# Edge phase: mask prefetch moved one block behind the index and query loads, and the guard on the gathered key/value slots moved from the sync queue to the gather queue

A Trainium2 kernel in raw Bass, reviewed for correctness before it was run.

## The reference

~~~python
import numpy as np
import jax
import jax.numpy as jnp
def _softmax(x, axis=-1):
    return jax.nn.softmax(x, axis=axis)
def _gelu(x):
    return jax.nn.gelu(x, approximate=True)
def _silu(x):
    return jax.nn.silu(x)
def _sigmoid(x):
    return jax.nn.sigmoid(x)
def _layernorm(x, axis=-1, eps=1e-05):
    m = jnp.mean(x, axis=axis, keepdims=True)
    v = jnp.var(x, axis=axis, keepdims=True)
    return (x - m) / jnp.sqrt(v + eps)
def _scatter_add(tgt, idx, src, axis=0):
    return tgt.at[idx].add(src)
def _segment_sum(src, seg, n):
    return jax.ops.segment_sum(src, seg, n)
kernel_name = 'mk_gnn_ffn_d1_gnn_r8_314423'
def setup_inputs(seed: int=0):
    np.random.seed(seed)
    _w = jnp.asarray
    def _rec_inputs():
        import jax
        import jax.numpy as jnp
        _gk = jax.random.key(seed)
        x = -0.0003713 + 1 * jax.random.normal(jax.random.fold_in(_gk, 1), (6250, 256), jnp.float32)
        _s = jax.random.randint(jax.random.fold_in(_gk, 2), (50000,), 0, 6250, jnp.int32)
        _d = jax.random.randint(jax.random.fold_in(_gk, 3), (50000,), 0, 6250, jnp.int32)
        _loop = jnp.arange(6250, dtype=jnp.int32)
        src = jnp.concatenate([_s, _d, _loop])
        dst = jnp.concatenate([_d, _s, _loop])
        _o = jnp.argsort(dst, stable=True)
        src = src[_o]
        dst = dst[_o]
        return (x, src, dst)
    x, src, dst = _rec_inputs()
    def _L0_gnn_setup():
        import jax, jax.numpy as jnp
        import numpy as np
        H, C, D = (4, 16, 256)
        HC = H * C
        N_NODES, N_EDGES = (6250, 200000)
        def _lin_params(key, out_dim, in_dim):
            k1, k2 = jax.random.split(key)
            s = 1.0 / np.sqrt(in_dim).astype(np.float32)
            W = jax.random.uniform(k1, (out_dim, in_dim), minval=-s, maxval=s, dtype=jnp.float32)
            b = jax.random.uniform(k2, (out_dim,), minval=-s, maxval=s, dtype=jnp.float32)
            return (W, b)
        def _transformer_conv(x, edge_index, Wq, bq, Wk, bk, Wv, bv, Ws, bs):
            N = x.shape[0]
            src, dst = (edge_index[0], edge_index[1])
            q = (x @ Wq.T + bq).reshape(N, H, C)
            k = (x @ Wk.T + bk).reshape(N, H, C)
            v = (x @ Wv.T + bv).reshape(N, H, C)
            logits = (q[dst] * k[src]).sum(-1) * (1.0 / np.sqrt(C).astype(np.float32))
            m = jax.ops.segment_max(logits, dst, num_segments=N)
            e = jnp.exp(logits - m[dst])
            denom = jax.ops.segment_sum(e, dst, num_segments=N)
            alpha = e / (denom[dst] + 1e-16)
            msg = v[src] * alpha[..., None]
            out = jax.ops.segment_sum(msg, dst, num_segments=N).reshape(N, HC)
            return out + x @ Ws.T + bs
        key = jax.random.key(seed)
        ks = jax.random.split(key, 12)
        x = jax.random.normal(ks[0], (N_NODES, D), dtype=jnp.float32)
        edge_index = jax.random.randint(ks[1], (2, N_EDGES), 0, N_NODES, dtype=jnp.int32)
        Wq1, bq1 = _lin_params(ks[2], HC, D)
        Wk1, bk1 = _lin_params(ks[3], HC, D)
        Wv1, bv1 = _lin_params(ks[4], HC, D)
        Ws1, bs1 = _lin_params(ks[5], HC, D)
        Wq2, bq2 = _lin_params(ks[6], HC, HC)
        Wk2, bk2 = _lin_params(ks[7], HC, HC)
        Wv2, bv2 = _lin_params(ks[8], HC, HC)
        Ws2, bs2 = _lin_params(ks[9], HC, HC)
        Wo, bo = _lin_params(ks[10], D, HC)
        return dict(x=x, edge_index=edge_index, Wq1=Wq1, bq1=bq1, Wk1=Wk1, bk1=bk1, Wv1=Wv1, bv1=bv1, Ws1=Ws1, bs1=bs1, Wq2=Wq2, bq2=bq2, Wk2=Wk2, bk2=bk2, Wv2=Wv2, bv2=bv2, Ws2=Ws2, bs2=bs2, Wo=Wo, bo=bo)
    _L0_gnn_all = _L0_gnn_setup()
    _L0_gnn_in = {k: v for k, v in _L0_gnn_all.items() if k in ('Wq1', 'bq1', 'Wk1', 'bk1', 'Wv1', 'bv1', 'Ws1', 'bs1', 'Wq2', 'bq2', 'Wk2', 'bk2', 'Wv2', 'bv2', 'Ws2', 'bs2', 'Wo', 'bo')}
    del _L0_gnn_all
    def _L0_ffn_setup():
        import jax, jax.numpy as jnp
        import numpy as np
        BN_EPS = 0.001
        def _bn(h, g, b, m, v):
            return g * (h - m) * jax.lax.rsqrt(v + BN_EPS) + b
        key = jax.random.key(seed)
        ks = jax.random.split(key, 8)
        B, F, Df = (256, 64, 256)
        E, H, D = (8, 256, 256)
        s1 = 1.0 / np.sqrt(Df)
        s2 = 1.0 / np.sqrt(H)
        return {'x': jax.random.normal(ks[0], (B, F, Df), jnp.float32), 'Wr': jax.random.normal(ks[1], (Df, E), jnp.float32) * s1, 'br': jnp.zeros((E,), jnp.float32), 'W1': jax.random.normal(ks[2], (E, Df, H), jnp.float32) * s1, 'b1': jnp.zeros((E, H), jnp.float32), 'g1': jnp.ones((E, H), jnp.float32), 'be1': jnp.zeros((E, H), jnp.float32), 'm1': jnp.zeros((E, H), jnp.float32), 'v1': jnp.ones((E, H), jnp.float32), 'W2': jax.random.normal(ks[3], (E, H, H), jnp.float32) * s2, 'b2': jnp.zeros((E, H), jnp.float32), 'g2': jnp.ones((E, H), jnp.float32), 'be2': jnp.zeros((E, H), jnp.float32), 'm2': jnp.zeros((E, H), jnp.float32), 'v2': jnp.ones((E, H), jnp.float32), 'Wo': jax.random.normal(ks[4], (E, H, D), jnp.float32) * s2, 'bo': jnp.zeros((E, D), jnp.float32)}
    _L0_ffn_all = _L0_ffn_setup()
    _L0_ffn_in = {k: v for k, v in _L0_ffn_all.items() if k in ('Wr', 'br', 'W1', 'b1', 'g1', 'be1', 'm1', 'v1', 'W2', 'b2', 'g2', 'be2', 'm2', 'v2', 'Wo', 'bo')}
    del _L0_ffn_all
    return {'x': x, 'src': src, 'dst': dst, 'L0_gnn_Wq1': _L0_gnn_in['Wq1'], 'L0_gnn_bq1': _L0_gnn_in['bq1'], 'L0_gnn_Wk1': _L0_gnn_in['Wk1'], 'L0_gnn_bk1': _L0_gnn_in['bk1'], 'L0_gnn_Wv1': _L0_gnn_in['Wv1'], 'L0_gnn_bv1': _L0_gnn_in['bv1'], 'L0_gnn_Ws1': _L0_gnn_in['Ws1'], 'L0_gnn_bs1': _L0_gnn_in['bs1'], 'L0_gnn_Wq2': _L0_gnn_in['Wq2'], 'L0_gnn_bq2': _L0_gnn_in['bq2'], 'L0_gnn_Wk2': _L0_gnn_in['Wk2'], 'L0_gnn_bk2': _L0_gnn_in['bk2'], 'L0_gnn_Wv2': _L0_gnn_in['Wv2'], 'L0_gnn_bv2': _L0_gnn_in['bv2'], 'L0_gnn_Ws2': _L0_gnn_in['Ws2'], 'L0_gnn_bs2': _L0_gnn_in['bs2'], 'L0_gnn_Wo': _L0_gnn_in['Wo'], 'L0_gnn_bo': _L0_gnn_in['bo'], 'L0_ffn_Wr': _L0_ffn_in['Wr'], 'L0_ffn_br': _L0_ffn_in['br'], 'L0_ffn_W1': _L0_ffn_in['W1'], 'L0_ffn_b1': _L0_ffn_in['b1'], 'L0_ffn_g1': _L0_ffn_in['g1'], 'L0_ffn_be1': _L0_ffn_in['be1'], 'L0_ffn_m1': _L0_ffn_in['m1'], 'L0_ffn_v1': _L0_ffn_in['v1'], 'L0_ffn_W2': _L0_ffn_in['W2'], 'L0_ffn_b2': _L0_ffn_in['b2'], 'L0_ffn_g2': _L0_ffn_in['g2'], 'L0_ffn_be2': _L0_ffn_in['be2'], 'L0_ffn_m2': _L0_ffn_in['m2'], 'L0_ffn_v2': _L0_ffn_in['v2'], 'L0_ffn_Wo': _L0_ffn_in['Wo'], 'L0_ffn_bo': _L0_ffn_in['bo']}
def reference(x, src, dst, L0_gnn_Wq1, L0_gnn_bq1, L0_gnn_Wk1, L0_gnn_bk1, L0_gnn_Wv1, L0_gnn_bv1, L0_gnn_Ws1, L0_gnn_bs1, L0_gnn_Wq2, L0_gnn_bq2, L0_gnn_Wk2, L0_gnn_bk2, L0_gnn_Wv2, L0_gnn_bv2, L0_gnn_Ws2, L0_gnn_bs2, L0_gnn_Wo, L0_gnn_bo, L0_ffn_Wr, L0_ffn_br, L0_ffn_W1, L0_ffn_b1, L0_ffn_g1, L0_ffn_be1, L0_ffn_m1, L0_ffn_v1, L0_ffn_W2, L0_ffn_b2, L0_ffn_g2, L0_ffn_be2, L0_ffn_m2, L0_ffn_v2, L0_ffn_Wo, L0_ffn_bo):
    import jax
    import jax.numpy as jnp
    def _L0_gnn_ref(x, edge_index, Wq1, bq1, Wk1, bk1, Wv1, bv1, Ws1, bs1, Wq2, bq2, Wk2, bk2, Wv2, bv2, Ws2, bs2, Wo, bo):
        import jax, jax.numpy as jnp
        import numpy as np
        H, C, D = (4, 16, 256)
        HC = H * C
        N_NODES, N_EDGES = (6250, 200000)
        def _lin_params(key, out_dim, in_dim):
            k1, k2 = jax.random.split(key)
            s = 1.0 / np.sqrt(in_dim).astype(np.float32)
            W = jax.random.uniform(k1, (out_dim, in_dim), minval=-s, maxval=s, dtype=jnp.float32)
            b = jax.random.uniform(k2, (out_dim,), minval=-s, maxval=s, dtype=jnp.float32)
            return (W, b)
        def _transformer_conv(x, edge_index, Wq, bq, Wk, bk, Wv, bv, Ws, bs):
            N = x.shape[0]
            src, dst = (edge_index[0], edge_index[1])
            q = (x @ Wq.T + bq).reshape(N, H, C)
            k = (x @ Wk.T + bk).reshape(N, H, C)
            v = (x @ Wv.T + bv).reshape(N, H, C)
            logits = (q[dst] * k[src]).sum(-1) * (1.0 / np.sqrt(C).astype(np.float32))
            m = jax.ops.segment_max(logits, dst, num_segments=N)
            e = jnp.exp(logits - m[dst])
            denom = jax.ops.segment_sum(e, dst, num_segments=N)
            alpha = e / (denom[dst] + 1e-16)
            msg = v[src] * alpha[..., None]
            out = jax.ops.segment_sum(msg, dst, num_segments=N).reshape(N, HC)
            return out + x @ Ws.T + bs
        h = jax.nn.relu(_transformer_conv(x, edge_index, Wq1, bq1, Wk1, bk1, Wv1, bv1, Ws1, bs1))
        h = jax.nn.relu(_transformer_conv(h, edge_index, Wq2, bq2, Wk2, bk2, Wv2, bv2, Ws2, bs2))
        return jax.nn.sigmoid(h @ Wo.T + bo)
    def _L0_ffn_ref(x, Wr, br, W1, b1, g1, be1, m1, v1, W2, b2, g2, be2, m2, v2, Wo, bo):
        import jax, jax.numpy as jnp
        import numpy as np
        BN_EPS = 0.001
        def _bn(h, g, b, m, v):
            return g * (h - m) * jax.lax.rsqrt(v + BN_EPS) + b
        feat = jnp.mean(x, axis=0)
        w = jax.nn.softmax(feat @ Wr + br, axis=-1)
        h = jnp.einsum('bfd,edh->bfeh', x, W1) + b1
        h = jax.nn.relu(_bn(h, g1, be1, m1, v1))
        h = jnp.einsum('bfeh,ehk->bfek', h, W2) + b2
        h = jax.nn.relu(_bn(h, g2, be2, m2, v2))
        y = jnp.einsum('bfeh,ehd->bfed', h, Wo) + bo
        return jnp.einsum('bfed,fe->bfd', y, w)
    edge_index = jnp.stack([src, dst])
    x = x + _L0_gnn_ref(_layernorm(x, axis=-1), edge_index, L0_gnn_Wq1, L0_gnn_bq1, L0_gnn_Wk1, L0_gnn_bk1, L0_gnn_Wv1, L0_gnn_bv1, L0_gnn_Ws1, L0_gnn_bs1, L0_gnn_Wq2, L0_gnn_bq2, L0_gnn_Wk2, L0_gnn_bk2, L0_gnn_Wv2, L0_gnn_bv2, L0_gnn_Ws2, L0_gnn_bs2, L0_gnn_Wo, L0_gnn_bo)
    x = x + _L0_ffn_ref(_layernorm(x, axis=-1)[None], L0_ffn_Wr, L0_ffn_br, L0_ffn_W1, L0_ffn_b1, L0_ffn_g1, L0_ffn_be1, L0_ffn_m1, L0_ffn_v1, L0_ffn_W2, L0_ffn_b2, L0_ffn_g2, L0_ffn_be2, L0_ffn_m2, L0_ffn_v2, L0_ffn_Wo, L0_ffn_bo)[0]
    return x
_drawn_inputs = setup_inputs
def setup_inputs(seed=0):
    import zlib
    import numpy as np
    out = dict(_drawn_inputs(seed))
    spreads = {'L0_ffn_br': (0.0, 0.269),
     'L0_ffn_b1': (0.0, 0.357),
     'L0_ffn_g1': (1.0, 0.2),
     'L0_ffn_be1': (0.0, 0.364),
     'L0_ffn_m1': (0.0, 0.357),
     'L0_ffn_v1': (1.0, 0.6),
     'L0_ffn_b2': (0.0, 0.1),
     'L0_ffn_g2': (1.0, 0.2),
     'L0_ffn_be2': (0.0, 0.1),
     'L0_ffn_m2': (0.0, 0.1),
     'L0_ffn_v2': (1.0, 0.6),
     'L0_ffn_bo': (0.0, 0.1)}
    factors = {'L0_gnn_Wq1': 8.0,
     'L0_gnn_bq1': 8.0,
     'L0_gnn_Wk1': 8.0,
     'L0_gnn_bk1': 8.0,
     'L0_gnn_Wv1': 8.0,
     'L0_gnn_bv1': 8.0,
     'L0_gnn_Ws1': 3.428,
     'L0_gnn_bs1': 8.0,
     'L0_gnn_Wq2': 8.0,
     'L0_gnn_bq2': 8.0,
     'L0_gnn_Wk2': 8.0,
     'L0_gnn_bk2': 8.0,
     'L0_gnn_Wv2': 4.583,
     'L0_gnn_bv2': 8.0,
     'L0_gnn_Ws2': 2.886,
     'L0_gnn_bs2': 8.0,
     'L0_gnn_bo': 3.532}
    for name, (base, spread) in spreads.items():
        noise = np.random.default_rng([zlib.crc32(name.encode()), seed]).standard_normal(out[name].shape)
        drawn = base * np.exp(spread * noise) if base else spread * noise
        out[name] = jnp.asarray(drawn.astype(out[name].dtype))
    for name, factor in factors.items():
        out[name] = (out[name] * factor).astype(out[name].dtype)
    return out
~~~

## The kernel before

This version passed the check below.

Parts that the change does not touch are left out, as marked.

~~~python
from contextlib import ExitStack
import numpy as np
import concourse.bass as bass
from concourse import mybir
F32 = mybir.dt.float32
F32R = mybir.dt.float32r
BF16 = mybir.dt.bfloat16
I32 = mybir.dt.int32
ALU = mybir.AluOpType
ACT = mybir.ActivationFunctionType
AX = mybir.AxisListType
ts = bass.ts
P = 128
N, E, D = 6250, 106250, 256
HEADS, CH = 4, 16
HC = HEADS * CH
EXPERTS, HID = 8, 256
EXPERT_LAYERS = ("W1", "W2", "Wo")
KC = D // P
LN_EPS, BN_EPS, DEN_EPS = 1e-5, 1e-3, 1e-16
NT = -(-N // P)
NP = NT * P
GROUP = 7
NG = NT // GROUP
assert NG * GROUP == NT
STREAMS = 2
STEP = 512
TPB = STEP // P
UNROLL = 4
BLOCKS = -(-E // (STREAMS * STEP * UNROLL)) * UNROLL
STEPS = BLOCKS // UNROLL
HALF = BLOCKS * STEP
EP = STREAMS * HALF
ROW = HC + 2 * HEADS
DEN, MAX = HC, HC + HEADS
SROWS, SCOLS = 425, 250
assert SROWS * SCOLS == E
NEG = -3.0e38
SKIP = float(1 << 22)
Q0, K0, S0 = 0, HC, 3 * HC
PROJ = 4 * HC
HTOK = GROUP * P // 2
GTOK = GROUP * P
assert STEPS - 2 == len(EXPERT_LAYERS) * EXPERTS
def each_group(eng, body):
    body(0)
    with eng.Fori(1, NG) as g:
        body(g)
def wait_past(eng, done, count):
    if not isinstance(count, int) or count >= 1:
        eng.wait_ge(done, count)
class Steps:
# ... lines 53 to 58 left out
def build(nc, d):
    kv_t = nc.dram_tensor("kv_table", [NP, 2 * HC], F32, kind="Internal").ap()
    q_t = nc.dram_tensor("q_table", [NP, HC], F32, kind="Internal").ap()
    qz_t = nc.dram_tensor("q_at_starts", [EP, HC], F32, kind="Internal").ap()
    sum_t = nc.dram_tensor("running_sums", [EP, ROW], F32, kind="Internal").ap()
    mask_t = nc.dram_tensor("masks", [STREAMS, BLOCKS, 2 * STEP], BF16, kind="Internal").ap()
    qz_blocks = qz_t.rearrange("(b j p s) c -> b p j (s c)", j=TPB, p=P, s=STREAMS)
    sum_blocks = sum_t.rearrange("(b j p s) c -> b p j (s c)", j=TPB, p=P, s=STREAMS)
    kv_nodes = kv_t.rearrange("(i p) c -> p i c", p=P)
    q_nodes = q_t.rearrange("(i p) c -> p i c", p=P)
    with ExitStack() as whole:
        def keep(name, shape, dt=F32):
            return whole.enter_context(nc.sbuf_tensor(name, shape, dt))
        first = whole.enter_context(ExitStack())
        identity = keep("identity", [P, P])
        head_sum = keep("head_sum", [P, P])
        pick = keep("pick", [P, STREAMS * HEADS])
        start_row = keep("start_row", [P, NT], I32)
        end_row = keep("end_row", [P, NT], I32)
# ... lines 78 to 83 left out
        proj = first.enter_context(nc.sbuf_tensor("proj", [P, NT, PROJ], F32))
# ... lines 85 to 111 left out
        with ExitStack() as phase:
            def sb(name, shape, dt=F32):
                return phase.enter_context(nc.sbuf_tensor(name, shape, dt))
            def pb(name):
                return phase.enter_context(nc.psum_tensor(name, [P, 512], F32))
            def sem(name):
                return whole.enter_context(nc.semaphore(name))
            FILLS = 16
# ... lines 120 to 142 left out
            zeros = sb("zeros", [P, EP * HC // P // 32])
            dst_b = sb("dst_b", [BLOCKS, STREAMS, STEP], I32)
            prev_b = sb("prev_b", [BLOCKS, STREAMS, STEP], I32)
            mask_b = sb("mask_b", [BLOCKS, STREAMS, 2, STEP], BF16)
            w1t = sb("w1t", [P, KC, PROJ])
            b1 = sb("b1", [P, PROJ])
# ... lines 149 to 171 left out
            def _(sp):
                sp.dma_start(samples_i[:, :], d["samples"].partition_broadcast(P)).then_inc(samples_in, 16)
                sp.dma_start(dst_b[:, :, :], d["dst"].rearrange("(s b c) -> b s c", s=STREAMS, c=STEP)).then_inc(edges_in, 16)
                sp.dma_start(prev_b[:, :, :], d["prev"].rearrange("(s b c) -> b s c", s=STREAMS, c=STEP)).then_inc(edges_in, 16)
                sp.dma_start(x_sb[:, :, :], d["x"].rearrange("(i p) c -> p i c", p=P)).then_inc(x_in, 16)
                sp.dma_start(w1t[:, :, :], d["proj1_w"].rearrange("(k p) c -> p k c", p=P)).then_inc(w_in, 16)
                sp.dma_start(b1[:, :], d["proj1_b"].partition_broadcast(P)).then_inc(w_in, 16)
                sp.dma_start(cut_ix[:, :], d["cut"]).then_inc(cut_in, 16)
                sp.wait_ge(zeroed, 1)
                for m in range(FILLS):
                    if m >= 2:
                        sp.wait_ge(filled[m % 2], 16 * (m // 2))
                    if m == 2:
                        sp.wait_ge(masks_made, 1)
                        for s in range(STREAMS):
                            sp.dma_start(mask_t[s], mask_b[:, s, :, :].rearrange("b m c -> b (m c)")).then_inc(masks_out, 16)
                    sp.dma_start(fill[m], zeros[:, :].unsqueeze(1).to_broadcast([P, 32 // FILLS, EP * HC // P // 32])).then_inc(filled[m % 2], 16)
                store_tables(sp, projected, GROUP, stored)
                sp.wait_ge(masks_out, 16 * STREAMS)
            @block.gpsimd
            def _(pool):
# ... lines 193 to 202 left out
                pool.affine_select(out=pick[:, :], in_=pick[:, :], compare_op=ALU.not_equal, fill=1.0,
                                   base=0, pattern=[[-CH, STREAMS * HEADS]], channel_multiplier=1).then_inc(constants, 1)
                blocks = head_sum[:, :].rearrange("p (j c) -> p j c", c=CH)
                pool.affine_select(out=blocks, in_=blocks, compare_op=ALU.is_ge, fill=0.0, base=0,
# ... lines 207 to 261 left out
            def _(pe):
                pe.wait_ge(constants, 5)
                pe.wait_ge(w_in, 32)
                def group(g):
                    for k in range(GROUP + 1):
                        if k < GROUP:
                            t = GROUP * g + k
                            pe.wait_ge(xhat_ready, t + 1)
                            pe.wait_ge(xT_ready, t if k == 0 else t - 1)
                            for c in range(KC):
                                ins = pe.transpose(psT[k % 2][:, P * c:P * (c + 1)], xh[:, k % 2, P * c:P * (c + 1)], identity[:, :])
                            ins.then_inc(turned, 1)
                        if k >= 1:
                            u, t = k - 1, GROUP * g + k - 1
                            pe.wait_ge(xT_ready, t + 1)
                            before = 4 if u >= 4 else GROUP - 4 if u < 3 else GROUP
                            wait_past(pe, projected, t - before + 1)
                            for c in range(KC):
                                ins = pe.matmul(psP[u % 4][:, 0:PROJ], xT[:, u % 2, c, :], w1t[:, c, :],
                                                start=(c == 0), stop=(c == KC - 1))
                            ins.then_inc(product, 1)
                each_group(pe, group)
                pe.wait_ge(started, 1)
                pe.matmul(psN[:, 0:NT], shift[:, :], start[:, 0:NT], start=True, stop=False)
                pe.matmul(psN[:, 0:NT], wrap[:, :], start[:, 1:NT + 1], start=False, stop=True).then_inc(shifted, 1)
            @block.vector
            def _(dve):
                dve.memset(eps[:, :], LN_EPS).then_inc(eps_set, 1)
                step = Steps(dve, dve_step)
                dve.wait_ge(numbered, 1)
                step(dve.tensor_copy(node[:, :], node_i[:, :]))
                dve.wait_ge(samples_in, 16)
                step(dve.tensor_copy(samples[:, :], samples_i[:, :]))
                step(dve.tensor_scalar(half_less[:, :], node[:, :], -0.5, None, ALU.add))
                dve.sem_inc(samples_ready, 1)
                dve.wait_ge(edges_in, 32)
                step(dve.tensor_tensor(mask_b[:, :, 0, :], dst_b[:, :, :], prev_b[:, :, :], ALU.is_equal))
                step(dve.memset(mask_b[0:1, 1, 0, 0:1], 0.0))
                step(dve.tensor_scalar(mask_b[:, :, 1, :], mask_b[:, :, 0, :], -NEG, NEG, ALU.mult, ALU.add))
                dve.sem_inc(masks_made, 1)
                dve.wait_ge(x_in, 16)
                with dve.Fori(0, NG) as g:
                    for u in range(GROUP):
                        ins = dve.bn_stats(stat[:, ts(GROUP * g + u, 1), :].rearrange("p i c -> p (i c)"), x_sb[:, GROUP * g + u, :])
                    ins.then_inc(stats_done, 1)
                dve.wait_ge(stats_done, NG)
                step_norm = Steps(dve, stats_done, NG)
                layer_norm_moments(step_norm, mv[:, :, 0], mv[:, :, 1], stat)
                dve.sem_inc(aggregated, 1)
                dve.wait_ge(rooted, 1)
                step_norm(dve.reciprocal(rstd[:, :], rstd[:, :]))
                step_norm(dve.scalar_tensor_tensor(mean_less[:, :], mv[:, :, 0], -1.0, rstd[:, :], ALU.mult, ALU.mult))
                dve.sem_inc(normed, 1)
                dve.wait_ge(w_in, 32)
                with dve.Fori(0, NG) as g:
                    for k in range(GROUP):
                        t = GROUP * g + k
                        dve.wait_ge(product, t + 1)
                        dve.tensor_tensor(proj[:, t, :], psP[k % 4][:, 0:PROJ], b1[:, :], ALU.add).then_inc(projected, 1)
                    of = ts(g, GROUP)
                    step_row = Steps(dve, row_step, 2 * g)
                    dve.wait_ge(chunks, g + 1)
                    step_row(dve.tensor_tensor(below[:, :, :], chunk[:, of, :],
                                               node[:, of].unsqueeze(2).to_broadcast([P, GROUP, SCOLS]), ALU.is_lt))
                    step_row(dve.tensor_reduce(found[:, of], below[:, :, :], AX.X, ALU.add))
                step(dve.memset(start[:, NT:NT + 1], float(E)))
                step(dve.scalar_tensor_tensor(start[:, 0:NT], chunk_no[:, :], float(SCOLS), found[:, :], ALU.mult, ALU.add))
                dve.sem_inc(started, 1)
                dve.wait_ge(shifted, 1)
                step(dve.tensor_copy(nxt[:, :], psN[:, 0:NT]))
                first = start[:, 0:NT]
                step(dve.tensor_tensor(present[:, :], nxt[:, :], first, ALU.is_gt))
                step(dve.tensor_scalar(t0[:, :], first, float(HALF), 1.0 - 2 * HALF, ALU.is_ge, ALU.mult))
                step(dve.scalar_tensor_tensor(t0[:, :], first, 2.0, t0[:, :], ALU.mult, ALU.add))
                step(dve.tensor_scalar(t1[:, :], present[:, :], -SKIP, SKIP, ALU.mult, ALU.add))
                step(dve.tensor_tensor(start_row[:, :], t0[:, :], t1[:, :], ALU.add))
                dve.sem_inc(rows_ready, 1)
                step(dve.tensor_scalar(t0[:, :], first, float(HALF), None, ALU.is_lt))
                step(dve.scalar_tensor_tensor(t0[:, :], nxt[:, :], float(HALF), t0[:, :], ALU.is_gt, ALU.mult))
                step(dve.tensor_scalar(span_bias[:, :], t0[:, :], -NEG, NEG, ALU.mult, ALU.add))
                step(dve.tensor_scalar(nxt[:, :], nxt[:, :], -1.0, 0.0, ALU.add, ALU.max))
                step(dve.tensor_scalar(t0[:, :], nxt[:, :], float(HALF), 1.0 - 2 * HALF, ALU.is_ge, ALU.mult))
                step(dve.scalar_tensor_tensor(end_row[:, :], nxt[:, :], 2.0, t0[:, :], ALU.mult, ALU.add))
        def edge_sem(name):
            return whole.enter_context(nc.semaphore(name))
        ix_in = [edge_sem(f"ix_in{u}") for u in range(UNROLL)]
        kv_in = [edge_sem(f"kv_in{u}") for u in range(UNROLL)]
        q_in = [edge_sem(f"q_in{u}") for u in range(UNROLL)]
        mask_in = [edge_sem(f"mask_in{u}") for u in range(UNROLL)]
        rows_out = [edge_sem(f"rows_out{i}") for i in range(2)]
        cleared, kq_turned, v_turned, out_turned = (edge_sem(n) for n in ("cleared", "kq_turned", "v_turned", "out_turned"))
        q_held, kq_ready, logits_ready, carried, top_ready = (edge_sem(n) for n in (
            "q_held", "kq_ready", "logits_ready", "carried", "top_ready"))
        grown, gaps_ready, ex_ready, weighted, v_summed, d_summed, copied, gathering = (edge_sem(n) for n in (
            "grown", "gaps_ready", "ex_ready", "weighted", "v_summed", "d_summed", "copied", "gathering"))
        w_in, w_high, w_parted = (edge_sem(n) for n in ("expert_w_in", "expert_w_high", "expert_w_parted"))
        def edge_phase(layer):
            with ExitStack() as phase:
                def sb(name, shape, dt=F32):
                    return phase.enter_context(nc.sbuf_tensor(f"{name}_{layer}", shape, dt))
                def pb(name):
                    return phase.enter_context(nc.psum_tensor(f"{name}_{layer}", [P, STEP], F32))
                U = UNROLL
                ix = sb("ix", [P, U, TPB * STREAMS], I32)
                kv = sb("kv", [P, U, TPB, STREAMS * 2 * HC])
                qz = sb("qz", [P, U, TPB, STREAMS * HC])
                mask = sb("mask", [P, U, 2, STEP], BF16)
                held_q = sb("held_q", [P, 2, STEP])
                kq = sb("kq", [P, 2, STEP])
                top = sb("top", [P, U, 1 + STEP])
                gap = sb("gap", [P, 2, 2, STEP])
                ex = sb("ex", [P, 2, 2, STEP])
                wv = sb("wv", [P, 2, STEP])
                run_v = sb("run_v", [P, U, STEP])
                run_d = sb("run_d", [P, U, STEP])
                rows = sb("rows", [P, 2, TPB, STREAMS, ROW])
                if layer == 1:
                    w_raw = sb("w_raw", [P, KC * HID])
                kT = [pb(f"kT{i}") for i in range(2)]
                qT = [pb(f"qT{i}") for i in range(2)]
                vT, logit, outT = pb("vT"), pb("logit"), pb("outT")
                restT = pb("restT")[:, 0:2 * TPB * STREAMS * HEADS].rearrange("p (m j h) -> p m j h", m=2, j=TPB)
                block = phase.enter_context(nc.Block())
                past = STEPS * layer
                peeled = 2
                def each_step(eng, body):
                    for i in range(past, past + peeled):
                        body(i)
                    with eng.Fori(past + peeled, past + STEPS) as i:
                        body(i)
                def each_block(eng, stages, before=None, after=None):
                    def body(i):
                        if before and layer == 1 and not isinstance(i, int):
                            before(i - past - peeled)
                        blocks(i)
                        if after and layer == 1 and not isinstance(i, int):
                            after(i - past - peeled)
                    def blocks(i):
                        for u in range(U):
                            for lag, stage in enumerate(stages):
                                b = U * i + u - lag
                                if not isinstance(i, int) or b >= U * past:
                                    stage(b, (u - lag) % U, i if u >= lag else i - 1)
                    each_step(eng, body)
                    for late in range(1, len(stages)):
                        for lag in range(late, len(stages)):
                            b = U * (past + STEPS) + late - 1 - lag
                            stages[lag](b, b % U, b // U)
                @block.sync
                def _(sp):
                    def body(i):
                        for u in range(U):
                            b = U * i + u
                            wait_past(sp, kq_turned, b - U + 1)
                            wait_past(sp, gaps_ready, b - U + 1)
                            wait_past(sp, v_turned, b - U + 1)
                            sp.dma_start(ix[:, u, :], d["src"][b - BLOCKS * layer]).then_inc(ix_in[u], 16)
                            sp.dma_start(qz[:, u, :, :], qz_blocks[b - BLOCKS * layer]).then_inc(q_in[u], 16)
                            for s in range(STREAMS):
                                sp.dma_start(mask[HC * s:HC * (s + 1), u, :, :].rearrange("p m c -> p (m c)"),
                                             mask_t[s, b - BLOCKS * layer].partition_broadcast(HC)).then_inc(mask_in[u], 16)
                    def with_weights(i):
                        body(i)
                        if layer == 1 and not isinstance(i, int):
                            n = i - past - peeled
                            sp.wait_ge(w_parted, n + 1)
                            sp.dma_start(w_raw[:, :], d["expert_w"][n]).then_inc(w_in, 16)
                    each_step(sp, with_weights)
                @block.gpsimd
                def _(pool):
                    def body(i):
                        for u in range(U):
                            pool.wait_ge(ix_in[u], 16 * i + 16)
                            pool.sem_inc(gathering, 1)
                            for j in range(TPB):
                                for s in range(STREAMS):
                                    n = STREAMS * j + s
                                    pool.indirect_dma_start(kv[:, u, j, 2 * HC * s:2 * HC * (s + 1)], None, kv_t,
                                                            bass.IndirectOffsetOnAxis(ix[:, u, n:n + 1], 0),
                                                            bounds_check=NP - 1, oob_is_err=False).then_inc(kv_in[u], 16)
                    each_step(pool, body)
                @block.tensor
                def _(pe):
                    def turn_kq(b, u, i):
                        pe.wait_ge(kv_in[u], 16 * TPB * STREAMS * (i + 1))
                        pe.wait_ge(q_in[u], 16 * i + 16)
                        wait_past(pe, kq_ready, b - 1)
                        for j in range(TPB):
                            pe.transpose(kT[u % 2][:, P * j:P * (j + 1)], kv[:, u, j, 0::2], identity[:, :])
                            ins = pe.transpose(qT[u % 2][:, P * j:P * (j + 1)], qz[:, u, j, :], identity[:, :])
                        ins.then_inc(kq_turned, 1)
                    def logits(b, u, i):
                        pe.wait_ge(kq_ready, b + 1)
                        wait_past(pe, gaps_ready, b)
                        pe.matmul(logit[:, :], head_sum[:, :], kq[:, u % 2, :], start=True, stop=True)\
                            .then_inc(logits_ready, 1)
                    def turn_v(b, u, i):
                        wait_past(pe, weighted, b)
                        for j in range(TPB):
                            ins = pe.transpose(vT[:, P * j:P * (j + 1)], kv[:, u, j, 1::2], identity[:, :])
                        ins.then_inc(v_turned, 1)
                    def turn_results(b, u, i):
                        pe.wait_ge(v_summed, b + 1)
                        pe.wait_ge(d_summed, b + 1)
                        wait_past(pe, copied, 3 * b)
                        for j in range(TPB):
                            of = slice(P * j, P * (j + 1))
                            pe.transpose(outT[:, of], run_v[:, u, of], identity[:, :])
                            pe.matmul(restT[:, 0, j, :], run_d[:, u, of], pick[:, :], start=True, stop=True)
                            ins = pe.matmul(restT[:, 1, j, :], top[:, u, 1 + P * j:1 + P * (j + 1)], pick[:, :],
                                            start=True, stop=True)
                        ins.then_inc(out_turned, 1)
                    each_block(pe, [turn_kq, logits, turn_v, turn_results])
                @block.vector
                def _(dve):
                    dve.memset(held_q[:, 1, STEP - 1:STEP], 0.0).then_inc(cleared, 1)
                    dve.memset(top[:, U - 1, STEP:STEP + 1], 0.0).then_inc(cleared, 1)
                    dve.memset(run_v[:, U - 1, STEP - 1:STEP], 0.0).then_inc(cleared, 1)
                    dve.memset(run_d[:, U - 1, STEP - 1:STEP], 0.0).then_inc(cleared, 1)
                    dve.wait_ge(cleared, 4 * layer + 4)
                    if layer == 1:
                        dve.sem_inc(w_parted, 1)
                    def part_low(n):
                        dve.wait_ge(w_high, n + 1)
                        dve.tensor_tensor(w_lo[:, n, :], w_raw[:, :], w_hi[:, n, :].bitcast(F32),
                                          ALU.subtract).then_inc(w_parted, 1)
                    def hold_q(b, u, i):
                        h = u % 2
                        dve.wait_ge(kq_turned, b + 1)
                        dve.wait_ge(mask_in[u], 32 * i + 32)
                        wait_past(dve, q_held, b)
                        dve.tensor_tensor_scan(held_q[:, h, :], mask[:, u, 0, :], qT[h][:, :],
                                               held_q[:, 1 - h, STEP - 1:STEP], ALU.mult, ALU.add).then_inc(q_held, 1)
                        dve.wait_ge(q_held, b + 1)
                        wait_past(dve, logits_ready, b - 1)
                        dve.tensor_tensor(kq[:, h, :], kT[h][:, :], held_q[:, h, :], ALU.mult).then_inc(kq_ready, 1)
                    def maximum(b, u, i):
                        h = u % 2
                        before, now = top[:, u, 0:STEP], top[:, u, 1:1 + STEP]
                        last = top[:, (u - 1) % U, STEP:STEP + 1]
                        wait_past(dve, top_ready, b)
                        wait_past(dve, out_turned, b - U + 1)
                        dve.tensor_copy(top[:, u, 0:1], last).then_inc(carried, 1)
                        dve.wait_ge(logits_ready, b + 1)
                        dve.tensor_tensor_scan(now, mask[:, u, 1, :], logit[:, :], last,
                                               ALU.add, ALU.max).then_inc(top_ready, 1)
                        dve.wait_ge(top_ready, b + 1)
                        dve.wait_ge(carried, b + 1)
                        wait_past(dve, ex_ready, b - 1)
                        dve.tensor_tensor(gap[:, h, 1, :], before, now, ALU.subtract).then_inc(grown, 1)
                        dve.tensor_tensor(gap[:, h, 0, :], logit[:, :], now, ALU.subtract).then_inc(grown, 1)
                        dve.wait_ge(grown, 2 * b + 2)
                        dve.tensor_tensor(gap[:, h, 1, :], gap[:, h, 1, :], mask[:, u, 1, :], ALU.add).then_inc(gaps_ready, 1)
                    def sums(b, u, i):
                        h = u % 2
                        dve.wait_ge(ex_ready, b + 1)
                        dve.wait_ge(v_turned, b + 1)
                        dve.tensor_tensor(wv[:, h, :], vT[:, :], ex[:, h, 0, :], ALU.mult).then_inc(weighted, 1)
                        wait_past(dve, out_turned, b - U + 1)
                        wait_past(dve, d_summed, b)
                        dve.tensor_tensor_scan(run_d[:, u, :], ex[:, h, 1, :], ex[:, h, 0, :],
                                               run_d[:, (u - 1) % U, STEP - 1:STEP], ALU.mult, ALU.add).then_inc(d_summed, 1)
                        dve.wait_ge(weighted, b + 1)
                        wait_past(dve, v_summed, b)
                        dve.tensor_tensor_scan(run_v[:, u, :], ex[:, h, 1, :], wv[:, h, :],
                                               run_v[:, (u - 1) % U, STEP - 1:STEP], ALU.mult, ALU.add).then_inc(v_summed, 1)
                    each_block(dve, [hold_q, maximum, sums], after=part_low)
                @block.scalar
                def _(act):
                    def weights(b, u, i):
                        h = u % 2
                        act.wait_ge(gaps_ready, b + 1)
                        wait_past(act, v_summed, b - 1)
                        act.activation(ex[:, h, :, :].rearrange("p m c -> p (m c)"),
                                       gap[:, h, :, :].rearrange("p m c -> p (m c)"), ACT.Exp).then_inc(ex_ready, 1)
                    def store(b, u, i):
                        h = u % 2
                        act.wait_ge(out_turned, b + 1)
                        wait_past(act, rows_out[h], 16 * (U // 2 * i + u // 2))
                        flat = rows[:, h, :, :, :].rearrange("p j s c -> p (j s) c")
                        act.activation(flat[:, :, 0:HC], outT[:, :].rearrange("p (r c) -> p r c", c=HC),
                                       ACT.Copy).then_inc(copied, 1)
                        for m, at in enumerate((DEN, MAX)):
                            act.activation(flat[:, :, at:at + HEADS],
                                           restT[:, m, :, :].rearrange("p j (s h) -> p (j s) h", h=HEADS),
                                           ACT.Copy).then_inc(copied, 1)
                        act.wait_ge(copied, 3 * b + 3)
                        act.dma_start(sum_blocks[b - BLOCKS * layer], rows[:, h, :, :, :].rearrange("p j s c -> p j (s c)"))\
                            .then_inc(rows_out[h], 16)
                    def part_high(n):
                        act.wait_ge(w_in, 16 * n + 16)
                        act.activation(w_hi[:, n, :], w_raw[:, :], ACT.Copy).then_inc(w_high, 1)
                    each_block(act, [weights, lambda b, u, i: None, store], before=part_high)
                    for h in range(2):
                        act.wait_ge(rows_out[h], 16 * BLOCKS // 2 * (layer + 1))
        all4 = [P, GROUP, HEADS]
        all64 = [P, GROUP, HEADS, CH]
        def by_head(a):
            return a.rearrange("p i (h c) -> p i h c", c=CH)
        class NodeResults:
            DISTANCES, SUMS, FINISH = 4, 8, 2
            def __init__(self, sb):
                self.cut = sb("cut", [P, ROW])
                self.mb = sb("mb", [P, GROUP, HEADS])
                self.mm = sb("mm", [P, GROUP, HEADS])
                self.wt = sb("wt", [P, GROUP, 2, HEADS])
                self.wx = sb("wx", [P, GROUP, 2, HEADS])
                self.den = sb("den", [P, GROUP, HEADS])
                self.part = sb("part", [P, GROUP, HEADS])
                self.ov = sb("ov", [P, GROUP, HC])
                self.h = sb("h", [P, GROUP, HC])
            def distances(self, dve, step, of, fin):
                step(dve.tensor_tensor(self.mb[:, :, :], span_bias[:, of].unsqueeze(2).to_broadcast(all4),
                                       self.cut[:, MAX:MAX + HEADS].unsqueeze(1).to_broadcast(all4), ALU.add))
                step(dve.tensor_tensor(self.mm[:, :, :], self.mb[:, :, :], fin[:, :, MAX:MAX + HEADS], ALU.max))
                step(dve.tensor_tensor(self.wt[:, :, 0, :], fin[:, :, MAX:MAX + HEADS], self.mm[:, :, :], ALU.subtract))
                step(dve.tensor_tensor(self.wt[:, :, 1, :], self.mb[:, :, :], self.mm[:, :, :], ALU.subtract))
            def sum_parts(self, dve, step, of, fin):
                step(dve.tensor_tensor(self.den[:, :, :], fin[:, :, DEN:DEN + HEADS], self.wx[:, :, 0, :], ALU.mult))
                step(dve.tensor_tensor(self.part[:, :, :], self.cut[:, DEN:DEN + HEADS].unsqueeze(1).to_broadcast(all4),
                                       self.wx[:, :, 1, :], ALU.mult))
                step(dve.scalar_tensor_tensor(self.den[:, :, :].rearrange("p i h -> p (i h)"), self.den[:, :, :].rearrange("p i h -> p (i h)"),
                                              DEN_EPS, self.part[:, :, :].rearrange("p i h -> p (i h)"), ALU.add, ALU.add))
                step(dve.reciprocal(self.den[:, :, :], self.den[:, :, :]))
# ... lines 586 to 598 left out
        def node_phase():
            with ExitStack() as phase:
                def sb(name, shape, dt=F32):
                    return phase.enter_context(nc.sbuf_tensor(f"{name}_n", shape, dt))
                def pb(name):
                    return phase.enter_context(nc.psum_tensor(f"{name}_n", [P, 512], F32))
                def sem(name):
                    return whole.enter_context(nc.semaphore(f"{name}_n"))
                G = GROUP
                AHEAD = 3
# ... lines 609 to 621 left out
                QUADS = (slice(0, 4), slice(4, G))
# ... lines 623 to 627 left out
                def _(sp):
                    sp.dma_start(res.cut[:, :], sum_t[2 * (HALF - 1)].partition_broadcast(P)).then_inc(cut_in, 16)
                    sp.dma_start(w_sb[:, :], d["proj2"]).then_inc(w_in, 16)
                    store_tables(sp, projected, 4, stored)
# ... lines 632 to 695 left out
                def _(dve):
                    dve.memset(hT[HC:HC + 1, :], 1.0).then_inc(ones, 1)
                    dve.wait_ge(cut_in, 16)
                    COMB = res.DISTANCES + res.SUMS + res.FINISH
# ... lines 700 to 719 left out
        def expert_phase():
            with ExitStack() as phase:
                def sb(name, shape, dt=F32):
                    return phase.enter_context(nc.sbuf_tensor(f"{name}_x", shape, dt))
                def pb(name):
                    return phase.enter_context(nc.psum_tensor(f"{name}_x", [P, 512], F32))
                def sem(name):
                    return whole.enter_context(nc.semaphore(f"{name}_x"))
                G = GROUP
                LH, LO = HID // P, EXPERTS * HID // P
# ... lines 730 to 772 left out
                TURN_H, PROJECT, TURN_Y = 0, 2, 6
                ROUTE, TURN_GATE, BIAS = 10, 11, 13
                USES = 17
# ... lines 776 to 779 left out
                def wait_free(pe, p, use):
                    count = reads_before(p, use)
                    if not isinstance(count, int) or count >= 1:
                        pe.wait_ge(bank_read[use % 2], count)
                def wait_read(eng, p, use):
# ... lines 785 to 789 left out
                QUADS = (slice(0, 4), slice(4, G))
                order = [(0, 0)] + [z for e in range(EXPERTS) for z in ((e, 1), (e + 1, 0))][:-1]
                place = {z: 4 * n for n, z in enumerate(order)}
                PER = 4 * len(order)
                OUTS = EXPERTS * G
                FREE_RELUED, FREE_PARTED, FREE_OUT, FREE_ADDED = 2 * len(psH), 4, G, len(psO)
# ... lines 796 to 805 left out
                def _(sp):
                    sp.sem_inc(stored, 16)
                    sp.dma_start(bn[:, :, :, :], d["bn"]).then_inc(bn_in, 16)
                    for to, name in ((wo[:, :], d["wo_bo"]),
                                     (wr[:, :, :], d["wr"].rearrange("(k p) e -> p k e", p=P)),
                                     (br[:, :], d["br"].partition_broadcast(P)), (bo8[:, :], d["bo8"]),
                                     (res.cut[:, :], sum_t[2 * (HALF - 1)].partition_broadcast(P))):
                        sp.dma_start(to, name).then_inc(consts_in, 16)
                    with sp.Fori(0, NG) as g:
# ... lines 815 to 1020 left out
                def _(dve):
# ... lines 1022 to 1038 left out
                    COMB, NORM, SMAX = res.DISTANCES + res.SUMS + res.FINISH, 8, 5
# ... lines 1040 to 1162 left out
        w_hi = whole.enter_context(nc.sbuf_tensor("expert_w_hi", pieces, F32R))
        w_lo = whole.enter_context(nc.sbuf_tensor("expert_w_lo", pieces, F32R))
        edge_phase(1)
        expert_phase()
def kernel(**inputs):
# ... lines 1168 to 1181 left out
    arrays = {
        "x": x,
        "src": np.ascontiguousarray(src.reshape(STREAMS, BLOCKS, TPB, P).transpose(1, 3, 2, 0).reshape(BLOCKS, P, TPB * STREAMS)),
        "dst": dst,
        "prev": np.concatenate([np.full(1, -1, np.int32), dst[:-1]]),
# ... lines 1187 to 1201 left out
    for name, v in arrays.items():
        d[name] = nc.dram_tensor(f"in_{name}", v.shape, mybir.dt.from_np(v.dtype), kind="ExternalInput").ap()
        feed[f"in_{name}"] = v
    d["out"] = nc.dram_tensor("out", (NP, D), F32, kind="ExternalOutput").ap()
# ... lines 1206 to 1209 left out
~~~

## The change

The sync queue should fetch edge indices and query rows further ahead, without first waiting until the value half of a slot has been transposed. That wait moves to the gather queue, which is the engine that overwrites `kv`. Mask loads trail by one block, so the sync queue needs only `gaps_ready` of one block earlier before it runs on. The mask of the last block is loaded after the loop.

~~~diff
--- before.py
+++ after.py
@@ -408,31 +408,36 @@
                             b = U * (past + STEPS) + late - 1 - lag
                             stages[lag](b, b % U, b // U)
                 @block.sync
                 def _(sp):
+                    def load_masks(b, u):
+                        for s in range(STREAMS):
+                            sp.dma_start(mask[HC * s:HC * (s + 1), u, :, :].rearrange("p m c -> p (m c)"),
+                                         mask_t[s, b - BLOCKS * layer].partition_broadcast(HC)).then_inc(mask_in[u], 16)
                     def body(i):
                         for u in range(U):
                             b = U * i + u
                             wait_past(sp, kq_turned, b - U + 1)
-                            wait_past(sp, gaps_ready, b - U + 1)
-                            wait_past(sp, v_turned, b - U + 1)
+                            wait_past(sp, gaps_ready, b - U)
                             sp.dma_start(ix[:, u, :], d["src"][b - BLOCKS * layer]).then_inc(ix_in[u], 16)
                             sp.dma_start(qz[:, u, :, :], qz_blocks[b - BLOCKS * layer]).then_inc(q_in[u], 16)
-                            for s in range(STREAMS):
-                                sp.dma_start(mask[HC * s:HC * (s + 1), u, :, :].rearrange("p m c -> p (m c)"),
-                                             mask_t[s, b - BLOCKS * layer].partition_broadcast(HC)).then_inc(mask_in[u], 16)
+                            if not isinstance(i, int) or b > U * past:
+                                load_masks(b - 1, (u - 1) % U)
                     def with_weights(i):
                         body(i)
                         if layer == 1 and not isinstance(i, int):
                             n = i - past - peeled
                             sp.wait_ge(w_parted, n + 1)
                             sp.dma_start(w_raw[:, :], d["expert_w"][n]).then_inc(w_in, 16)
                     each_step(sp, with_weights)
+                    load_masks(U * (past + STEPS) - 1, U - 1)
                 @block.gpsimd
                 def _(pool):
                     def body(i):
                         for u in range(U):
+                            b = U * i + u
                             pool.wait_ge(ix_in[u], 16 * i + 16)
+                            wait_past(pool, v_turned, b - U + 1)
                             pool.sem_inc(gathering, 1)
                             for j in range(TPB):
                                 for s in range(STREAMS):
                                     n = STREAMS * j + s
~~~

## The check

The check is the build for the chip, then a run in the instruction-level simulator with its race detector on. The run must end, and the outputs must be finite and agree with the reference within bounds. The ways it can end:

A. it passes
B. a data race: two accesses to the same memory (SBUF, PSUM or DRAM) that nothing orders, a PSUM bank conflict among them
C. a semaphore race: a wait that different increments can meet, or an increment or clear that is not ordered with a wait and can change what the wait sees
D. deadlock or hang: instructions wait on each other for ever, whether the build finds the cycle, the simulator stops, or the run times out
E. NaN or inf turns up in an output or on the way
F. wrong values: finite, but they differ from the reference by more than the check allows
G. a read of memory that was never written or still holds another tile's data, or an access out of bounds
H. the build refuses the kernel: no space, an operand or instruction that the hardware rules do not allow, or a check of the builder such as low-precision accumulation
I. the chip stops the program with an error

## The review, before the run

Numbers first. `BLOCKS` is 104, `STEPS` is 26 and `U` is 4. Layer 0 runs blocks 0 to 103, and layer 1 runs 104 to 207. Slot `u` is `b % 4`.

**`ix`.** It is overwritten for block b after `wait_past(sp, kq_turned, b - U + 1)`. PE passes `pe.wait_ge(kv_in[u], 16 * TPB * STREAMS * (i + 1))` before it turns b-4, so all eight gathers have finished with their indices. Safe.

**`qz`.** Its only reader is `turn_kq`, and the same `kq_turned` wait covers it. Safe.

**`kv`.** The gathers for b now follow `wait_past(pool, v_turned, b - U + 1)`, so `turn_v(b-4)` is done. `turn_kq(b-4)` is covered through `ix_in[u]`, whose DMA was issued after the `kq_turned` wait. Layer 1 counts carry on from 104. Safe.

**Counts.** `ix_in` and `q_in` gain 16 per use and `kv_in` gains 128. `mask_in` gains 32, matching `32 * i + 32`. The first block of a layer skips the trailing load and the epilogue supplies the last, so each layer loads 104 masks. A slot's next increment cannot come before the previous wait on it has passed.

**Deadlock.** Mask b is issued in sync iteration b+1. That needs `kq_turned` through block b-3 and `gaps_ready` through b-4. DVE reaches `maximum(b-4)` after `hold_q(b-3)`, whose mask was issued in iteration b-2. No cycle.

With weights, the sync queue ends step i waiting on `w_parted` from the end of DVE step i-1. That DVE step needs masks up to 4i-1, issued at u=0 of sync step i, before the wait. The final mask follows the last `w_parted` wait and is not needed for it. No cycle.

**`mask` inside the loop.** Iteration b writes mask b-1 over that of block b-5. Row 1 is last read by the add that increments `gaps_ready`. `gaps_ready >= b - U` means blocks 0 to b-5 have passed it. Row 0 was read earlier by `hold_q(b-5)`. The shifted count is exact here.

**`mask` after the loop: the least trusted place.** `load_masks(U * (past + STEPS) - 1, U - 1)` has no wait of its own. By the loop's pattern it belongs to iteration 104, which would wait for `gaps_ready >= 100`. The last wait executed is iteration 103's: `gaps_ready >= 99`, which covers blocks 0 to 98. The epilogue writes mask 103 into slot 3, whose previous occupant is block 99.

The other waits do not cover it:
- `kq_turned >= 100` says only that block 99's keys and queries were transposed.
- DVE runs `hold_q(99), maximum(98), sums(97)`, then `hold_q(100), maximum(99)`. So `gaps_ready >= 99` orders the row 0 read of block 99, but not `maximum(99)`.
- `maximum(99)` reads row 1 of slot 3 in `dve.tensor_tensor_scan(now, mask[:, u, 1, :], logit[:, :], last,` and again in the last `gap` add.
- In layer 1 the final `w_parted` wait reaches the end of DVE step 24 of that layer, which stops at `maximum` of the local block 98. The same hole remains.

The overlap is also real in time. After `gaps_ready` reaches 99, DVE still has `sums(97)`, `hold_q(100)` and a copy to do before that scan. The Trainium skill ("VectorE: DVE Perf Modes") gives about 0.69 µs for a 512-column fp32 `tensor_tensor`, so the reads come several microseconds later. The sync queue has six DMAs left to issue, and "DMA: Bandwidth & Descriptors" in the Trainium skill puts a DMA's fixed cost near 2 µs. The new mask can land before or during the reads of the old one. Block 99 would then use block 103's segment starts in its maxima.

The race detector should report the DMA write against the DVE reads in layer 0, before any output comparison. `mask_in[3]` is not a semaphore race, because `hold_q(99)` has already passed its wait.

No dtypes, shapes, banks or allocations change. Dynamic mask indices start at 7, so none is negative.

Chances: A 4, B 88, C 2, D 2, E 0.5, F 2, G 0.5, H 0.5, I 0.5.

Forecast: B

## The result

The version failed with a data race.

~~~text
RaceCondition: Single-core race (core 0)
READ(mask_0) without proper synchronization with prior op WRITE(mask_0) that updates mask_in3 to 816, but this READ only waited on mask_in3 >= 800. The prior op is SDMA packets on HWDGE queue of SP (qSPDynamicHW) engines 0,1,2,3,4,5,6,7,8,9,10,11,12,13,14,15 (#453 on engine 0).
Prior Instruction I-1400 :  SP DMACopy out=[dt.bfloat16@mask_0_set+3072:[[4096, 64], [1, 1024]]] in=[dt.bfloat16@masks_set+105472:[[0, 64], [1, 1024]]] queue=qSPDynamicHW mode=Copy oob_is_err=True cce_op=AluOpType.bypass single_packet=False ant_dge_precooked=False  update:S[mask_in3]+=16
Current Instruction I-2398 : DVE TensorScalarPtr wait:S[logits_ready]>=R[DVE_tmp_2375] out=[dt.float32@top_0_set+1540:[[2052, 128], [1, 512]]] in=[dt.bfloat16@mask_0_set+3584:[[4096, 128], [1, 512]], dt.float32@top_0_set+1538:[[2052, 128], [1, 1]], dt.float32@logit_0_set:[[512, 128], [1, 512]]] op0=AluOpType.add reverse0=False op1=AluOpType.max reverse1=False apply_transpose=False is_tensor_scalar_addr=False is_scalar_tensor_tensor=True is_tensor_tensor_scan=True negate_second_output=False  update:S[top_ready]++1
~~~

## The repair

A later version passed the same check. Against the failing version:

~~~diff
--- before.py
+++ after.py
@@ -403,39 +403,35 @@
                                 if not isinstance(i, int) or b >= U * past:
                                     stage(b, (u - lag) % U, i if u >= lag else i - 1)
                     each_step(eng, body)
                     for late in range(1, len(stages)):
                         for lag in range(late, len(stages)):
                             b = U * (past + STEPS) + late - 1 - lag
                             stages[lag](b, b % U, b // U)
                 @block.sync
                 def _(sp):
-                    def load_masks(b, u):
-                        for s in range(STREAMS):
-                            sp.dma_start(mask[HC * s:HC * (s + 1), u, :, :].rearrange("p m c -> p (m c)"),
-                                         mask_t[s, b - BLOCKS * layer].partition_broadcast(HC)).then_inc(mask_in[u], 16)
                     def body(i):
                         for u in range(U):
                             b = U * i + u
                             wait_past(sp, kq_turned, b - U + 1)
-                            wait_past(sp, gaps_ready, b - U)
+                            wait_past(sp, gaps_ready, b - U + 1)
                             sp.dma_start(ix[:, u, :], d["src"][b - BLOCKS * layer]).then_inc(ix_in[u], 16)
                             sp.dma_start(qz[:, u, :, :], qz_blocks[b - BLOCKS * layer]).then_inc(q_in[u], 16)
-                            if not isinstance(i, int) or b > U * past:
-                                load_masks(b - 1, (u - 1) % U)
+                            for s in range(STREAMS):
+                                sp.dma_start(mask[HC * s:HC * (s + 1), u, :, :].rearrange("p m c -> p (m c)"),
+                                             mask_t[s, b - BLOCKS * layer].partition_broadcast(HC)).then_inc(mask_in[u], 16)
                     def with_weights(i):
                         body(i)
                         if layer == 1 and not isinstance(i, int):
                             n = i - past - peeled
                             sp.wait_ge(w_parted, n + 1)
                             sp.dma_start(w_raw[:, :], d["expert_w"][n]).then_inc(w_in, 16)
                     each_step(sp, with_weights)
-                    load_masks(U * (past + STEPS) - 1, U - 1)
                 @block.gpsimd
                 def _(pool):
                     def body(i):
                         for u in range(U):
                             b = U * i + u
                             pool.wait_ge(ix_in[u], 16 * i + 16)
                             wait_past(pool, v_turned, b - U + 1)
                             pool.sem_inc(gathering, 1)
                             for j in range(TPB):
~~~

## Which parts matter

Each of these was run through the same check:

- only the part of the repair at lines 420 to 424 (from `wait_past(sp, gaps_ready, b - U)`) of the failing version: failed with a data race ("RaceCondition: Single-core race (core 0) / WRITE(mask_0) without proper synchronization with prior op WRITE(mask_0) that updates mask_in3 to 816, but this WRITE only waited on mask_in3 >= 800. Both are SDMA packets (numbered per (queue, engine) ring, over the whole run, in the order their producers registered them): prior is packets on HWDGE queue of SP (qSPDynamicHW) engines 0,1,2,3,4,5,6,7,8,9,10,11,12,13,14,15 (#453 on engine 0); current is packets on HWDGE queue of SP (qSPDynamicHW) engines 0,1,2,3,4,5,6,7,8,9,10,11,12,13,14,15 (#455 on engine 0): sa")
- only the part of the repair at lines 432 to 432 (from `load_masks(U * (past + STEPS) - 1, U - 1)`) of the failing version: deadlocked ("DeadlockException: Deadlock detected! / simulate(): machine quiescent with 5 timeline(s) still parked — deadlock: /   core 0 I-2126: parked on SemWait { wait: SyncWait { sync_type: semaphore, id: 167, ant_name: Some("kq_ready"), wait_mode: sem_ge_imm, wait_value: Some(104), wait_reg: None }, receive_overhead_ns: 12 }")
- the repair without its part at lines 412 to 415 (from `def load_masks(b, u):`) of the failing version: passed the check

## Why

**The lines.** The fault is the unguarded call after the loop, `load_masks(U * (past + STEPS) - 1, U - 1)`, combined with the loosened `wait_past(sp, gaps_ready, b - U)`.

Inside the loop the looser wait matches its use. Iteration b loads the mask of block b-1 over that of block b-5, and `gaps_ready >= b - 4` covers blocks 0 to b-5. The last load has been moved out of the loop and has no iteration of its own, so no wait comes with it.

**The arithmetic, layer 0.**
- The call loads block 103 into slot 3, over block 99. That needs `gaps_ready >= 100`.
- The last wait executed is iteration 103's, `gaps_ready >= 99`, which covers blocks 0 to 98. `kq_turned >= 100` says that block 99's keys and queries were transposed, not that `maximum(99)` has run.
- DVE runs `maximum(98)`, `sums(97)`, `hold_q(100)`, `maximum(99)`. When `gaps_ready` reaches 99, `maximum(99)` has not read row 1 of slot 3.

**The message.** The source offset 105472 is 103 × 1024, so the mask is that of block 103. The destination `mask_0_set+3072` is slot 3, and its 64 partitions at the base make it the s = 0 half. Slot 3 stands at 32 × 25 = 800 before this block, so that half raises `mask_in3` to 816.

The reader takes `mask_0_set+3584`, which is slot 3, row 1, and writes `top_0_set+1540`, which is 3 × 513 + 1. It is the maximum scan. DVE's last wait on `mask_in3` was `32 * i + 32` = 800 with i = 24, in `hold_q(99)`. The scan is therefore block 99's, and the checker met the new write before it.

**What repairs it.** Two parts are needed together.
- Lines 420 to 424 load mask b in iteration b again, behind `wait_past(sp, gaps_ready, b - U + 1)`. For block 103 that is 100, so block 99's last mask read is done. The missing order now exists for this load, so together with the next part this is a cure.
- Line 432 removes the trailing call.

With only lines 420 to 424, block 103 is loaded twice into slot 3 with nothing between. The run reports that pair: the write to 816 is #453 on engine 0, and #455 is two DMAs later, the s = 0 half of the second load.

With only line 432, nothing loads block 103's mask. DVE's `hold_q(103)` comes first and needs `mask_in[3] >= 832`, which stops at 800. PE's `logits(103)`, in the code after PE's loop, then waits for `kq_ready` 104, which that `hold_q` would have given. This is the parked instruction in the message.

That run reached layer 0's last block with no race reported. This supports the reading that the trailing loads inside the loop are ordered.

**What has nothing to do with it.** Lines 412 to 415 define a helper that is unused after the repair, and leaving them in passed. The `v_turned` wait moved to the gather queue stays in the passing version, so that half of the change is sound under this check.

**A smaller repair, not run.** Keep the trailing loads and put `sp.wait_ge(gaps_ready, U * (past + STEPS) - U)` before the last call: 100 in layer 0, 204 in layer 1.

**Not settled.** The failing run stopped in layer 0. The same hole in layer 1 follows from the code but was not reached. No run shows what the outputs would have been.

## On a chip

Yes, it can do harm: the Trainium skill's architecture overview says the engines run in parallel and synchronise only through semaphores, and no semaphore holds this DMA back until DVE has read the old mask. If the write lands first, block 99's running maximum and its gaps use block 103's segment starts, silently and depending on timing. This rests on the code and that page; no chip run is shown.

## The review in hindsight

The forecast was right, and so were the place and the pair of accesses. The deciding step was to treat the load after the loop as iteration 104 of the loop's pattern and ask which wait it would have had: "By the loop's pattern it belongs to iteration 104, which would wait for `gaps_ready >= 100`. The last wait executed is iteration 103's: `gaps_ready >= 99`".

The review then listed DVE's order, `hold_q(99), maximum(98), sums(97)`, `hold_q(100), maximum(99)`. This showed that row 0 was covered and row 1 was not, and the instruction in the message is the scan it quoted. It also checked the other waits, `kq_turned` and `w_parted`, before concluding that none closed the hole.

Its finding that the shifted count is exact inside the loop agrees with the run that dropped only the trailing call: no race was reported before the deadlock. Its clearing of `kv` and the moved `v_turned` wait agrees with the passing repair, which keeps them. No real flaw is visible.

## What to carry to other kernels

When a load is delayed by one trip and its wait is loosened by one to match, check the piece peeled off after the loop separately: unless it is given its own wait on that semaphore, it inherits the last trip's, which is one short. Write down the block that each write displaces and the semaphore value proving that block's last read, for the prologue, the steady state and the tail. When undoing such a shift, put back the load and its tighter wait in the loop and remove the tail together: the runs above show that one alone gives a double write and the other a wait that is never met.
